# A change to a kernel

A Trainium2 kernel in raw Bass. Each change is traced through the code before it is run; then its result is given, and at the end why.

## The inputs

The reference program's inputs, by name, type and shape:

~~~text
x: float32 [4, 256, 256]
ctx_1024: float32 [4, 256, 128]
g_xattn: float32 [1]
g_ffn: float32 [1]
L0_xattn_in_proj_w: float32 [256, 128]
L0_xattn_conv_w: float32 [256, 1, 4]
L0_xattn_conv_b: float32 [256]
L0_xattn_x_proj_w: float32 [40, 256]
L0_xattn_dt_proj_w: float32 [256, 8]
L0_xattn_dt_proj_b: float32 [256]
L0_xattn_A_log: float32 [256, 16]
L0_xattn_D: float32 [256]
L0_ffn_w13: float32 [1408, 256]
L0_ffn_w2: float32 [256, 704]
L0_ffn_norm_w: float32 [704]
~~~

## The kernel

This version passes the check below. Parts that the changes do not touch are left out, as marked.

~~~python
import concourse.bass as bass
from concourse import mybir
from contextlib import ExitStack
fp32 = mybir.dt.float32
bf16 = mybir.dt.bfloat16
ALU = mybir.AluOpType
ACT = mybir.ActivationFunctionType
AX = mybir.AxisListType
P = 128
BATCH, L, DI = 4, 256, 256
DM = 128
NS, RANK, TAPS = 16, 8, 4
HALVES = DI // P
GN = 4
NG = NS // GN
HID = 704
HPAD = 768
FB = HPAD // P
UC = HID // 2
EPS = 1e-5
MAGIC = 1.5 * 2.0 ** 23
SMALL = 2.0 ** -8
CLAMP = 2.0 ** 60
BANK = 512
NWORK = 3
WARM = (8, 10)
NWP = 9
GT = 4
TICKS = GT * NG
CORE = [
# ... lines 31 to 34 left out
def tiles(b, i):
    return range(i, i + 1) if b == BATCH - 1 else range(HALVES)
def group(b, i):
    if b == BATCH - 1:
        return P * (i // 2), P, 2 * GN * (i % 2), 2 * GN
    return 0, L, GN * i, GN
def chain(b):
# ... lines 42 to 78 left out
    for i in range(HALVES):
        steps += [("iqT", i, "pe", 37.5 + i), ("iqT", i, "act", 38 + i), ("down", i, "pe", 39 + 0.5 * i),
                  ("final", i, "dve", 40 + 0.5 * i)]
    return steps
ONCE = [("warm", 0, "pe", -30), ("winT", 0, "pe", -29), ("winT", 0, "act", -28), ("xpwT", 0, "pe", -14.8),
        ("xpwT", 0, "act", -14.5), ("dtwT", 0, "pe", -14.4), ("dtwT", 0, "dve", -14), ("nega", 0, "act", -14.2),
        ("warm", 1, "pe", -13.5), ("diag", 0, "pool", -3)]
ONCE += [("sel", 0, "act", -16), ("xstat", 0, "dve", 1), ("xrs", 0, "act", 2), ("gates", 0, "dve", 3)]
for _i in range(NWP):
    ONCE += [("w", _i, "pe", _i - 12), ("w_hi", _i, "act", _i - 11), ("w_res", _i, "dve", _i - 10),
             ("w_mid", _i, "act", _i - 9), ("w_lo", _i, "pool", _i - 8)]
FILLS = {
    "winT": [("winT", "act")], "xpwT": [("xpwT", "act")], "dtwT": [("dtwT", "dve")], "w": [("w_res", "dve")],
    "ctxT": [("ctxT", "act")], "inproj": [("conv", "dve")], "xdbl": [("split", "dve")], "dtproj": [("absx", "act")],
    "yT": [("x1", "dve")], "xqT": [("xqT", "act")], "up": [("relu", "act"), ("gate", "dve")],
    "iqT": [("iqT", "act"), ("iqT", "act")], "down": [("final", "dve")],
}
def schedule():
    timed = [(t, name, e, 0, i) for name, i, e, t in ONCE]
    for b in range(BATCH):
        for name, i, e, t in chain(b):
            timed.append((TICKS * b + t, name, e, b, i))
        for g in range(NG):
            for name, e, t in CORE:
                timed.append((TICKS * b + GT * g + t, name, e, b, g))
    timed.sort(key=lambda s: s[0])
    return {e: [(name, b, i) for _, name, en, b, i in timed if en == e] for e in ("pe", "act", "dve", "pool")}
ORDER = schedule()
def number_banks():
    number = {}
    for name, b, i in ORDER["pe"]:
        for n in range(len(FILLS.get(name, []))):
            number[(name, b, i, n)] = len(number)
    by = [None] * len(number)
    for e in ("act", "dve"):
        count = 0
# ... lines 115 to 121 left out
WORK_AT, WORK_BY = number_banks()
def build(nc, a, out):
    ctx = ExitStack()
    with ctx:
        def sb(name, shape, dt=fp32):
            return ctx.enter_context(nc.sbuf_tensor(name, shape, dt))
        def sem(name):
            return ctx.enter_context(nc.semaphore(name))
# ... lines 130 to 147 left out
        normw = sb("normw", [P, HID])
# ... lines 149 to 164 left out
        du = sb("du", [P, 2, HALVES, L])
# ... lines 166 to 171 left out
        hb = sb("hb", [P, 3, HALVES, GN * L])
        cs = sb("cs", [P, 2, GN * L])
        edge = sb("edge", [P, HALVES, NS])
        carry = sb("carry", [P, HALVES, NS])
# ... lines 176 to 185 left out
        ru = sb("ru", [P, 2, HALVES, HPAD])
        gg = sb("gg", [P, 2, HALVES, HID])
        gw = sb("gw", [P, 2, HALVES, HID])
        ssq = sb("ssq", [P, BATCH, HALVES])
# ... lines 190 to 192 left out
        gam = sb("gam", [P, BATCH, HALVES])
        gc = sb("gc", [P, BATCH, HALVES])
        gos = sb("gos", [P, BATCH, HALVES])
        iqT = sb("iqT", [P, 2, HALVES, FB, P], bf16)
# ... lines 197 to 202 left out
        b_ps = ctx.enter_context(nc.psum_tensor("b_ps", [P, 2, BANK], fp32))
        c_ps = ctx.enter_context(nc.psum_tensor("c_ps", [P, 2, BANK], fp32))
        y_ps = ctx.enter_context(nc.psum_tensor("y_ps", [P, HALVES, L], fp32))
        w_ps = ctx.enter_context(nc.psum_tensor("w_ps", [P, NWORK, BANK], fp32))
        l_ctx0, l_ctx, l_win, l_conv, l_xpw, l_dtw, l_dtb, l_alog, l_x, l_w13, l_w2, l_nw, l_g, l_d = (
            sem(n) for n in ("l_ctx0", "l_ctx", "l_win", "l_conv", "l_xpw", "l_dtw", "l_dtb", "l_alog", "l_x",
                             "l_w13", "l_w2", "l_nw", "l_g", "l_d"))
# ... lines 210 to 212 left out
        pool_c = sem("pool_c")
        sel_ok = sem("sel_ok")
        work_full = sem("work_full")
        free = {"act": sem("work_free_act"), "dve": sem("work_free_dve")}
        winT_ok, dtwT_ok, nega_ok, gexp_ok = (sem(n) for n in ("winT_ok", "dtwT_ok", "nega_ok", "gexp_ok"))
        gates_ok, xmv_ok, xrs_ok = (sem(n) for n in ("gates_ok", "xmv_ok", "xrs_ok"))
        ctxT_ok, conv_e, clamp_ok, sig_ok, u_ok = (
            sem(n) for n in ("ctxT_ok", "conv_e", "clamp_ok", "sig_ok", "u_ok"))
        dtlow_ok, bcs_ok, abs_ok, q_ok, ql_ok, lw_ok, lns_ok, dt_ok, du_ok = (
            sem(n) for n in ("dtlow_ok", "bcs_ok", "abs_ok", "q_ok", "ql_ok", "lw_ok", "lns_ok", "dt_ok", "du_ok"))
        rr_ok, cubic_ok, soft_ok = (sem(n) for n in ("rr_ok", "cubic_ok", "soft_ok"))
        zn_ok, ze_ok, sz_ok = (sem(n) for n in ("zn_ok", "ze_ok", "sz_ok"))
        b_full, b_free, c_full, cs_ok = (sem(n) for n in ("b_full", "b_free", "c_full", "cs_ok"))
        dA_zero, dA_ok, scan_ok, hc_ok, red_ok = (sem(n) for n in ("dA_zero", "dA_ok", "scan_ok", "hc_ok", "red_ok"))
        edge_x, edge_ok, carry_ok, cut_ok = (sem(n) for n in ("edge_x", "edge_ok", "carry_ok", "cut_ok"))
        diag_ok, yz_ok = (sem(n) for n in ("diag_ok", "yz_ok"))
        fmv_ok, frs_ok, finv_ok, xqm_ok, xqT_ok = (
            sem(n) for n in ("fmv_ok", "frs_ok", "finv_ok", "xqm_ok", "xqT_ok"))
        gg_ok, gw_ok, ssq_ok = (sem(n) for n in ("gg_ok", "gw_ok", "ssq_ok"))
        gv_ok, grs_ok, iq_ok = (
            sem(n) for n in ("gv_ok", "grs_ok", "iq_ok"))
        stored = [sem("stored0"), sem("stored1")]
        whi_ok, wmid_ok, wlo_ok = (sem(n) for n in ("whi_ok", "wmid_ok", "wlo_ok"))
        block = ctx.enter_context(nc.Block())
        def bank(name, b, i, n=0):
            return w_ps[:, WORK_AT[(name, b, i, n)] % NWORK, :]
        def full(name, b, i, n=0):
            return WORK_AT[(name, b, i, n)] + 1
        def emptied(name, b, i, n=0):
            return WORK_BY[WORK_AT[(name, b, i, n)]][1]
        def tokens(b, i):
            return slice(P * tiles(b, i)[0], P * (tiles(b, i)[-1] + 1))
        def summed(b, i):
            return NG // 2 * (i + 1) if b == BATCH - 1 else NG
        def states(buf, b, i):
            return buf.rearrange("p (n l) -> p n l", l=group(b, i)[1])
        def wp_cols(i):
            if i < 6:
                kh, c0 = i // 3, (i % 3) * BANK
                n = min(BANK, 2 * HID - c0)
                return n, [w13T[:, s, kh, c0:c0 + n] for s in range(3)]
            c0 = (i - 6) * BANK
            return BANK, [w2T[:, s, c0:c0 + BANK] for s in range(3)]
        def products(eng, E, name, b, i):
            p = b % 2
            if name == "u":
                eng.wait_ge(sig_ok, b + 1)
                if b >= 2:
                    eng.wait_ge(yz_ok, b - 1)
                E.tensor_tensor(u[:, p], xc[:, :], sg[:, :], ALU.mult).then_inc(u_ok, 1)
            elif name == "cubic":
                eng.wait_ge(rr_ok, b + 1)
                E.tensor_tensor(rr[:, :], rr[:, :], q[:, :], ALU.mult).then_inc(cubic_ok, 1)
            elif name == "dtadd":
                eng.wait_ge(soft_ok, b + 1)
                eng.wait_ge(free["act"], emptied("dtproj", b, i))
                E.tensor_tensor(dt[:, p], xs[:, :], lw[:, :], ALU.add).then_inc(dt_ok, 1)
            elif name == "du":
                eng.wait_ge(dt_ok, b + 1)
                E.tensor_tensor(du[:, p], dt[:, p], u[:, p], ALU.mult).then_inc(du_ok, 1)
            elif name == "gated":
                eng.wait_ge(free["dve"], emptied("up", b, 2 * i + 1, 1))
                E.tensor_tensor(gg[:, p, i], gg[:, p, i], ru[:, p, i, 0:HID], ALU.mult).then_inc(gg_ok, 1)
                eng.wait_ge(gg_ok, HALVES * b + i + 1)
                if b + i == 0:
                    eng.wait_ge(l_nw, 16)
                E.tensor_tensor(gw[:, p, i], gg[:, p, i], normw[:, :], ALU.mult).then_inc(gw_ok, 1)
        @block.sync
        def _(sp):
            ctx_v = a["ctx_1024"].rearrange("b (h p) d -> p (b h) d", p=P)
            x_v = a["x"].rearrange("b (h p) l -> p b h l", p=P)
            xp = a["L0_xattn_x_proj_w"]
            def small(t, n):
                with nc.allow_non_contiguous_dma("one column of channels per half"):
                    return sp.dma_start(t[:, :], a["L0_xattn_" + n].rearrange("(h p) -> p h", p=P))
            sp.dma_start(ctx_in[:, 0:HALVES, :], ctx_v[:, 0:HALVES, :]).then_inc(l_ctx0, 16)
            sp.dma_start(win_in[:, :, :], a["L0_xattn_in_proj_w"].rearrange("(h p) d -> p h d", p=P)).then_inc(l_win, 16)
            sp.dma_start(convw[:, :, :], a["L0_xattn_conv_w"].rearrange("(h p) o k -> p h (o k)", p=P)).then_inc(l_conv, 16)
            small(convb, "conv_b").then_inc(l_conv, 16)
            sp.wait_ge(pool_k, 3)
            sp.dma_start(xpw_in[0:RANK, :], xp[0:RANK, :]).then_inc(l_xpw, 16)
            for r in range(1, 4):
                sp.dma_start(xpw_in[32 * r:32 * r + 2 * NS, :], xp[RANK:RANK + 2 * NS, :]).then_inc(l_xpw, 16)
            sp.dma_start(dtw_in[:, :, :], a["L0_xattn_dt_proj_w"].rearrange("(h p) r -> p h r", p=P)).then_inc(l_dtw, 16)
            small(dtb, "dt_proj_b").then_inc(l_dtb, 16)
            sp.dma_start(nega[:, :, :], a["L0_xattn_A_log"].rearrange("(h p) n -> p h n", p=P)).then_inc(l_alog, 16)
            sp.dma_start(w13_in[:, :, :], a["L0_ffn_w13"].rearrange("(t p) d -> p t d", p=P)).then_inc(l_w13, 16)
            sp.dma_start(w2_in[:, :, 0:HID], a["L0_ffn_w2"].rearrange("(h p) f -> p h f", p=P)).then_inc(l_w2, 16)
            sp.dma_start(ctx_in[:, HALVES:, :], ctx_v[:, HALVES:, :]).then_inc(l_ctx, 16)
            sp.dma_start(x[:, :], x_v).then_inc(l_x, 16)
            for i, n in enumerate(("g_xattn", "g_ffn")):
                sp.dma_start(gtmp[:, i:i + 1], a[n].unsqueeze(0).broadcast_to([P, 1])).then_inc(l_g, 16)
            small(dskip, "D").then_inc(l_d, 16)
            sp.dma_start(normw[:, :], a["L0_ffn_norm_w"].unsqueeze(0).broadcast_to([P, HID])).then_inc(l_nw, 16)
            out_v = out.rearrange("b (h p) d -> b h p d", p=P)
            for t in range(BATCH * HALVES):
                sp.wait_ge(free["dve"], emptied("down", t // HALVES, t % HALVES))
                sp.dma_start(out_v[t // HALVES, t % HALVES], fin[:, t % 2, :]).then_inc(stored[t % 2], 16)
            for t in range(2):
                sp.wait_ge(stored[t], 16 * BATCH * HALVES // 2)
        @block.gpsimd
        def _(pool):
            n = [0]
            def link(ins):
                n[0] += 1
                ins.then_inc(pool_c, 1)
                pool.wait_ge(pool_c, n[0])
            nc.gpsimd.memset(identf[:, :], 0.0).then_inc(pool_k, 1)
            nc.gpsimd.memset(pick[:, :], 0.0).then_inc(pool_k, 1)
            nc.gpsimd.memset(xpw_in[:, :], 0.0).then_inc(pool_k, 1)
            nc.gpsimd.memset(lnsmall[:, :], SMALL)
            pool.wait_ge(pool_k, 3)
            nc.gpsimd.affine_select(out=identf[:, :], in_=identf[:, :], compare_op=ALU.not_equal, fill=1.0, base=0,
                                    pattern=[[-1, P]], channel_multiplier=1).then_inc(pool_k, 1)
            for r in range(1, 4):
                link(nc.gpsimd.affine_select(out=pick[:, :], in_=pick[:, :], compare_op=ALU.not_equal, fill=1.0,
                                             base=-32 * r, pattern=[[-1, 2 * NS]], channel_multiplier=1))
            nc.gpsimd.memset(w2_in[:, :, HID:HPAD], 0.0).then_inc(pool_k, 1)
            nc.gpsimd.memset(dA[:, :, :, :, 0:1], 0.0).then_inc(dA_zero, 1)
            for name, b, i in ORDER["pool"]:
                p = b % 2
                k = b * NG + i
                if name in ("u", "cubic", "dtadd", "du", "gated"):
                    products(pool, nc.gpsimd, name, b, i)
                elif name == "sz":
                    pool.wait_ge(ze_ok, b + 1)
                    nc.gpsimd.tensor_tensor(ze[:, p], zn[:, :], ze[:, p], ALU.mult).then_inc(sz_ok, 1)
                elif name in ("out0", "out1"):
                    h = int(name[-1])
                    if h == 0:
                        pool.wait_ge(cs_ok, 2 * (k + 1))
                    pool.wait_ge(scan_ok, HALVES * k + h + 1)
                    if b == BATCH - 1 and i < 2:
                        s0, sn = group(b, i)[2:]
                        if i == 0 and h == 0:
                            pool.wait_ge(edge_ok, 1)
                        nc.gpsimd.tensor_tensor(carry[:, h, s0:s0 + sn], states(hb[:, k % 3, h], b, i)[:, :, P - 1],
                                                edge[:, h, s0:s0 + sn], ALU.mult).then_inc(carry_ok, 1)
                        pool.wait_ge(carry_ok, HALVES * i + h + 1)
                    nc.gpsimd.tensor_tensor(hb[:, k % 3, h], hb[:, k % 3, h], cs[:, k % 2], ALU.mult).then_inc(hc_ok, 1)
                elif name == "diag":
                    pool.wait_ge(l_d, 16)
                    for h in range(HALVES):
                        nc.gpsimd.tensor_scalar(diag[:, h], identf[:, :], dskip[:, h:h + 1], None,
                                                ALU.mult).then_inc(diag_ok, 1)
                elif name == "w_lo":
                    n_, parts = wp_cols(i)
                    pool.wait_ge(wmid_ok, i + 1)
                    nc.gpsimd.tensor_tensor(parts[2], wres[:, i % 3, 0:n_], parts[1], ALU.subtract).then_inc(wlo_ok, 1)
        @block.scalar
        def _(act):
            n = [0]
            act_fn = nc.scalar.activation
            def link(ins):
                n[0] += 1
                ins.then_inc(act_k, 1)
                act.wait_ge(act_k, n[0])
# ... lines 370 to 372 left out
            for name, b, i in ORDER["act"]:
                p = b % 2
                k = b * NG + i
                if name == "winT":
                    act.wait_ge(work_full, full("winT", 0, 0))
                    act_fn(winT[:, :], bank("winT", 0, 0)[:, 0:DI], ACT.Copy).then_inc(free["act"], 1)
                elif name == "xpwT":
                    act.wait_ge(work_full, full("xpwT", 0, 0))
                    act_fn(xpwT[:, :, :].rearrange("p h m -> p (h m)"), bank("xpwT", 0, 0)[:, 0:DI],
                           ACT.Copy).then_inc(free["act"], 1)
                elif name == "nega":
                    act.wait_ge(l_alog, 16)
# ... lines 385 to 388 left out
                elif name == "ctxT":
                    act.wait_ge(work_full, full("ctxT", b, i))
                    act_fn(ctxT[:, p], bank("ctxT", b, i)[:, 0:L], ACT.Copy).then_inc(free["act"], 1)
                elif name == "sigm0":
                    act.wait_ge(free["dve"], emptied("inproj", b, i))
                    act_fn(sg[:, :], xc[:, :], ACT.Exp, scale=-1.0).then_inc(conv_e, 1)
                elif name == "sigm1":
# ... lines 396 to 398 left out
                elif name == "absx":
# ... lines 400 to 406 left out
                    for h in range(HALVES):
                        last = act_fn(xs[:, h], d_ps[:, h], ACT.Relu, bias=dtb[:, h:h + 1])
                    last.then_inc(free["act"], 1)
                    act.wait_ge(abs_ok, b + 1)
                    act_fn(q[:, :], q[:, :], ACT.Exp, scale=-1.0).then_inc(q_ok, 1)
# ... lines 412 to 427 left out
                elif name in ("decay0", "decay1"):
# ... lines 429 to 432 left out
                    if k >= 2:
                        act.wait_ge(scan_ok, HALVES * (k - 2) + h + 1)
                    l0, ln, s0, sn = group(b, i)
                    dA_g = states(dA[:, k % 2, h].rearrange("p n l -> p (n l)"), b, i)
                    if b == BATCH - 1 and i < 2:
                        act_fn(dA_g[:, :, 0], pick[:, 0:sn], ACT.Copy, scale=0.0).then_inc(cut_ok, 1)
                    for s in range(sn):
                        last = act_fn(dA_g[:, s, 1:ln], dt[:, p, h, l0 + 1:l0 + ln], ACT.Exp,
                                      scale=nega[:, h, s0 + s:s0 + s + 1])
                    last.then_inc(dA_ok, 1)
                elif name == "edge":
                    act.wait_ge(edge_x, HALVES)
                    act_fn(edge[:, :, :], edge[:, :, :], ACT.Exp).then_inc(edge_ok, 1)
                elif name == "c_copy":
                    if k >= 2:
                        act.wait_ge(hc_ok, HALVES * (k - 1))
                    for c in range(2):
                        act.wait_ge(c_full, 2 * k + c + 1)
                        act_fn(cs[:, k % 2, c * BANK:(c + 1) * BANK], c_ps[:, c, :], ACT.Copy).then_inc(cs_ok, 1)
                elif name == "rs1":
                    act.wait_ge(fmv_ok, b + i + 1)
                    ts = slice(tiles(b, i)[0], tiles(b, i)[-1] + 1)
                    link(act_fn(frs[:, b, ts], fs[:, b, ts], ACT.Ln))
                    act_fn(fsd[:, b, ts], frs[:, b, ts], ACT.Exp, scale=0.5)
                    act_fn(frs[:, b, ts], frs[:, b, ts], ACT.Exp, scale=-0.5).then_inc(frs_ok, 1)
                elif name == "xqT":
                    act.wait_ge(work_full, full("xqT", b, i))
                    ts = slice(tiles(b, i)[0], tiles(b, i)[-1] + 1)
                    x_ps = bank("xqT", b, i).rearrange("p (k h t) -> p k h t", k=HALVES, h=HALVES)
                    act_fn(xqT[:, :, ts, :], x_ps[:, :, ts, :], ACT.Copy, bias=-MAGIC).then_inc(free["act"], 1)
                elif name == "relu":
                    h, c = i // 2, i % 2
                    act.wait_ge(work_full, full("up", b, i, 0))
                    act.wait_ge(finv_ok, b + 1 + (h if b == BATCH - 1 else 0))
                    act_fn(ru[:, p, h, c * UC:(c + 1) * UC], bank("up", b, i, 0)[:, 0:UC], ACT.Relu,
                           scale=finv[:, b, h:h + 1]).then_inc(free["act"], 1)
                elif name == "square":
                    act.wait_ge(gg_ok, HALVES * b + i + 1)
                    act_fn(ru[:, p, i, 0:HID], gg[:, p, i], ACT.Square, accum_out=ssq[:, b, i:i + 1]).then_inc(ssq_ok, 1)
                elif name == "rs2":
                    act.wait_ge(gv_ok, b + 1 + i)
                    hs = slice(i, i + 1) if b == BATCH - 1 else slice(0, HALVES)
                    link(act_fn(grs[:, b, hs], gv[:, b, hs], ACT.Ln))
                    act_fn(gsd[:, b, hs], grs[:, b, hs], ACT.Exp, scale=0.5)
                    act_fn(grs[:, b, hs], grs[:, b, hs], ACT.Exp, scale=-0.5).then_inc(grs_ok, 1)
                elif name == "iqT":
                    for c in range(2):
                        act.wait_ge(work_full, full("iqT", b, i, c))
                        act_fn(iqT[:, p, i, 3 * c:3 * c + 3, :].rearrange("p f t -> p (f t)"),
                               bank("iqT", b, i, c)[:, 0:3 * P], ACT.Copy, bias=-MAGIC).then_inc(free["act"], 1)
                elif name == "w_hi":
                    n_, parts = wp_cols(i)
                    act.wait_ge(work_full, full("w", 0, i))
                    act_fn(parts[0], bank("w", 0, i)[:, 0:n_], ACT.Copy).then_inc(whi_ok, 1)
                elif name == "w_mid":
                    n_, parts = wp_cols(i)
                    act.wait_ge(free["dve"], emptied("w", 0, i))
                    act_fn(parts[1], wres[:, i % 3, 0:n_], ACT.Copy).then_inc(wmid_ok, 1)
        @block.vector
        def _(dve):
            V = nc.vector
            n = [0]
            famx, gamx = {}, {}
            def link(ins):
                n[0] += 1
                ins.then_inc(dve_k, 1)
                dve.wait_ge(dve_k, n[0])
            def mark(ins):
                n[0] += 1
                ins.then_inc(dve_k, 1)
                return n[0]
            def newton(y, v, t):
                link(V.tensor_tensor(t, y, y, ALU.mult))
                link(V.tensor_tensor(t, t, v, ALU.mult))
                link(V.tensor_scalar(t, t, -0.5, 1.5, ALU.mult, ALU.add))
                link(V.tensor_tensor(y, y, t, ALU.mult))
            for name, b, i in ORDER["dve"]:
                p = b % 2
                k = b * NG + i
                if name in ("u", "cubic", "dtadd", "du", "gated"):
                    products(dve, V, name, b, i)
                elif name == "dtwT":
                    dve.wait_ge(work_full, full("dtwT", 0, 0))
                    V.tensor_copy(dtwT[:, :], bank("dtwT", 0, 0)[0:RANK, 0:DI]).then_inc(free["dve"], 1)
                elif name == "conv":
                    dve.wait_ge(work_full, full("inproj", b, i))
                    if b == 0:
                        dve.wait_ge(l_conv, 32)
                    h_ps = bank("inproj", b, i).rearrange("p (h l) -> p h l", h=HALVES)
                    at = [0] * HALVES
                    for h in range(HALVES):
                        at[h] = mark(V.tensor_scalar(xc[:, h], h_ps[:, h], convw[:, h, TAPS - 1:TAPS],
                                                     convb[:, h:h + 1], ALU.mult, ALU.add))
                    for s in range(1, TAPS):
                        for h in range(HALVES):
# ... lines 528 to 531 left out
                            if s < TAPS - 1 or h == 0:
                                at[h] = mark(last)
                    last.then_inc(free["dve"], 1)
                elif name == "clamp":
                    dve.wait_ge(conv_e, b + 1)
                    V.tensor_scalar(sg[:, :], sg[:, :], CLAMP, None, ALU.min).then_inc(clamp_ok, 1)
                elif name == "split":
                    x_ps = bank("xdbl", b, i)[:, 0:L]
                    dve.wait_ge(work_full, full("xdbl", b, i))
                    V.tensor_copy(dtlow[:, p], x_ps[0:RANK, :]).then_inc(dtlow_ok, 1)
                    link(V.tensor_copy(bcs[:, p], x_ps))
                    V.tensor_tensor(bcr[:, :], x_ps, bcs[:, p], ALU.subtract).then_inc(free["dve"], 1)
                    dve.wait_ge(free["dve"], emptied("xdbl", b, i))
                    link(V.tensor_copy(bcs[64:P, p], bcr[64:P, :]))
                    V.tensor_tensor(bcs[96:P, p], bcr[96:P, :], bcs[96:P, p], ALU.subtract).then_inc(bcs_ok, 1)
                elif name == "series":
                    dve.wait_ge(q_ok, b + 1)
                    V.tensor_scalar(lw[:, :], q[:, :], SMALL, None, ALU.max).then_inc(ql_ok, 1)
                    dve.wait_ge(ql_ok, b + 1)
                    link(V.tensor_scalar(q[:, :], q[:, :], SMALL, None, ALU.min))
# ... lines 552 to 561 left out
                elif name == "edge":
                    dve.wait_ge(nega_ok, 1)
                    dve.wait_ge(dt_ok, b + 1)
                    for h in range(HALVES):
                        V.tensor_scalar(edge[:, h], nega[:, h], dt[:, p, h, P:P + 1], None, ALU.mult).then_inc(edge_x, 1)
                elif name == "xstat":
                    dve.wait_ge(l_x, 16)
# ... lines 569 to 573 left out
                    dve.wait_ge(dve_k, at)
                    V.tensor_scalar(xt1[:, :], xmv[:, :, 1], EPS, None, ALU.add).then_inc(xmv_ok, 1)
                elif name == "gates":
                    dve.wait_ge(xrs_ok, 1)
# ... lines 578 to 589 left out
                elif name in ("mix0", "mix1"):
# ... lines 591 to 594 left out
                    if k >= 3:
                        dve.wait_ge(red_ok, HALVES * (k - 3) + h + 1)
                    l0, ln, s0, sn = group(b, i)
                    V.tensor_tensor(states(hb[:, k % 3, h], b, i), states(b_ps[:, :, :].rearrange("p c m -> p (c m)"), b, i),
                                    du[:, p, h, l0:l0 + ln].unsqueeze(1).broadcast_to([P, sn, ln]),
                                    ALU.mult).then_inc(b_free, 1)
                elif name in ("scan0", "scan1"):
                    h = int(name[-1])
                    if k == 0:
                        dve.wait_ge(dA_zero, 1)
                    dve.wait_ge(dA_ok, HALVES * k + h + 1)
                    dve.wait_ge(b_free, HALVES * k + h + 1)
                    if b == BATCH - 1 and i >= 2:
                        s0, sn = group(b, i)[2:]
                        first_col = states(hb[:, k % 3, h], b, i)[:, :, 0]
                        dve.wait_ge(carry_ok, HALVES * (i - 2) + h + 1)
                        link(V.tensor_tensor(first_col, first_col, carry[:, h, s0:s0 + sn], ALU.add))
                    V.tensor_tensor_scan(hb[:, k % 3, h], dA[:, k % 2, h].rearrange("p n l -> p (n l)"),
                                         hb[:, k % 3, h], 0.0, ALU.mult, ALU.add).then_inc(scan_ok, 1)
                elif name == "yz":
                    dve.wait_ge(red_ok, HALVES * (NG * b + summed(b, i)))
                    dve.wait_ge(sz_ok, b + 1)
                    l = tokens(b, i)
                    V.tensor_tensor(yz[:, p, :, l], y_ps[:, :, l], ze[:, p, :, l], ALU.mult).then_inc(yz_ok, 1)
                elif name == "x1":
# ... lines 620 to 622 left out
                    V.scalar_tensor_tensor(out=xb, in0=bank("yT", b, i)[:, 0:(t1 - t0) * DI], scalar=gates[:, 0:1], in1=xb,
                                           op0=ALU.mult, op1=ALU.add).then_inc(free["dve"], 1)
                    dve.wait_ge(free["dve"], emptied("yT", b, i))
                    for h in range(t0, t1):
                        at = mark(V.bn_stats(fstat[:, h], x[:, b, h]))
# ... lines 628 to 630 left out
                    dve.wait_ge(dve_k, at)
                    V.tensor_scalar(fs[:, b, t0:t1], fmv[:, b, t0:t1, 1], EPS, None, ALU.add).then_inc(fmv_ok, 1)
                    for h in range(t0, t1):
                        at = mark(V.tensor_scalar(xn[:, h], x[:, b, h], fmv[:, b, h, 0:1], None, ALU.subtract))
# ... lines 635 to 647 left out
                    V.tensor_tensor(finv[:, b, ts], fam[:, b, ts], frs[:, b, ts], ALU.mult).then_inc(finv_ok, 1)
                elif name == "gate":
                    h, c = i // 2, i % 2
                    dve.wait_ge(work_full, full("up", b, i, 1))
                    dve.wait_ge(free["act"], emptied("up", b, i, 0))
                    V.scalar_tensor_tensor(out=gg[:, p, h, c * UC:(c + 1) * UC], in0=bank("up", b, i, 1)[:, 0:UC],
                                           scalar=finv[:, b, h:h + 1], in1=ru[:, p, h, c * UC:(c + 1) * UC],
                                           op0=ALU.mult, op1=ALU.mult).then_inc(free["dve"], 1)
                elif name == "absmax":
                    dve.wait_ge(gw_ok, HALVES * b + i + 1)
                    at = mark(V.tensor_reduce(gam[:, b, i:i + 1], gw[:, p, i], AX.X, ALU.max, apply_absolute_value=True))
                    if b == BATCH - 1 or i == HALVES - 1:
                        hs = slice(i, i + 1) if b == BATCH - 1 else slice(0, HALVES)
                        dve.wait_ge(ssq_ok, HALVES * b + i + 1)
                        V.tensor_scalar(gv[:, b, hs], ssq[:, b, hs], 1.0 / HID, EPS, ALU.mult, ALU.add).then_inc(gv_ok, 1)
                        dve.wait_ge(dve_k, at)
                        gamx[b, i if b == BATCH - 1 else 0] = mark(V.tensor_scalar(gam[:, b, hs], gam[:, b, hs], 1.0 / 127.0, None, ALU.mult))
                elif name == "scale2":
                    hs = slice(i, i + 1) if b == BATCH - 1 else slice(0, HALVES)
                    dve.wait_ge(grs_ok, b + 1 + i)
                    dve.wait_ge(dve_k, gamx[b, i])
                    link(V.scalar_tensor_tensor(out=gt[:, b, hs], in0=gsd[:, b, hs], scalar=1e-5 / 127.0,
                                                in1=gam[:, b, hs], op0=ALU.mult, op1=ALU.max))
                    link(V.reciprocal(gc[:, b, hs], gt[:, b, hs]))
                    if b == 0:
                        link(V.memset(ru[:, :, :, HID:HPAD], MAGIC))
                elif name == "outscale":
                    hs = slice(i, i + 1) if b == BATCH - 1 else slice(0, HALVES)
                    newton(grs[:, b, hs], gv[:, b, hs], gos[:, b, hs])
                    link(V.scalar_tensor_tensor(out=gos[:, b, hs], in0=gt[:, b, hs], scalar=gates[:, 1:2],
                                                in1=grs[:, b, hs], op0=ALU.mult, op1=ALU.mult))
                elif name == "quant2":
                    V.tensor_scalar(ru[:, p, i, 0:HID], gw[:, p, i], gc[:, b, i:i + 1], MAGIC, ALU.mult, ALU.add).then_inc(iq_ok, 1)
                elif name == "final":
                    t = HALVES * b + i
# ... lines 683 to 685 left out
                    V.scalar_tensor_tensor(out=fin[:, t % 2], in0=bank("down", b, i)[:, 0:L], scalar=gos[:, b, i:i + 1],
                                           in1=x[:, b, i], op0=ALU.mult, op1=ALU.add).then_inc(free["dve"], 1)
                elif name == "w_res":
                    n_, parts = wp_cols(i)
# ... lines 690 to 692 left out
                    V.tensor_tensor(wres[:, i % 3, 0:n_], bank("w", 0, i)[:, 0:n_], parts[0],
                                    ALU.subtract).then_inc(free["dve"], 1)
        @block.tensor
        def _(pe):
            T = nc.tensor
            def claim(name, b, i, n=0):
                w = WORK_AT[(name, b, i, n)]
                if w >= NWORK:
                    who, count = WORK_BY[w - NWORK]
                    pe.wait_ge(free[who], count)
                return bank(name, b, i, n)
            for name, b, i in ORDER["pe"]:
# ... lines 705 to 731 left out
                elif name == "ctxT":
                    pe.wait_ge(l_ctx0 if b == 0 else l_ctx, 16)
                    ps = claim(name, b, i)
                    for h in range(HALVES):
                        last = T.transpose(ps[:, h * P:(h + 1) * P], ctx_in[:, HALVES * b + h, :], identf[:, :])
                    last.then_inc(work_full, 1)
                elif name == "inproj":
                    pe.wait_ge(free["act"], emptied("ctxT", b, i))
                    if b == 0:
                        pe.wait_ge(free["act"], emptied("winT", 0, 0))
                    ps = claim(name, b, i)
                    for h in range(HALVES):
                        last = T.matmul(ps[:, h * L:(h + 1) * L], winT[:, h * P:(h + 1) * P], ctxT[:, p], start=True, stop=True)
                    last.then_inc(work_full, 1)
                elif name == "xdbl":
                    pe.wait_ge(u_ok, b + 1)
                    if b == 0:
                        pe.wait_ge(free["act"], emptied("xpwT", 0, 0))
                    ps = claim(name, b, i)
                    for h in range(HALVES):
                        last = T.matmul(ps[:, 0:L], xpwT[:, h], u[:, p, h], start=(h == 0), stop=(h == HALVES - 1))
                    last.then_inc(work_full, 1)
                elif name == "dtproj":
                    pe.wait_ge(dtlow_ok, b + 1)
                    if b == 0:
                        pe.wait_ge(free["dve"], emptied("dtwT", 0, 0))
                    ps = claim(name, b, i)
                    for h in range(HALVES):
# ... lines 760 to 773 left out
                elif name == "bc_c":
# ... lines 775 to 778 left out
                    for c in range(2):
                        if k:
                            pe.wait_ge(cs_ok, 2 * (k - 1) + c + 1)
                        for s in range(sn // 2):
                            last = T.matmul(c_ps[:, c, s * ln:(s + 1) * ln], sel[:, NS + s0 + sn // 2 * c + s],
# ... lines 784 to 789 left out
                        pe.wait_ge(yz_ok, b + i)
                    pe.wait_ge(u_ok, b + 1)
                    l = tokens(b, i)
                    for h in range(HALVES):
                        T.matmul(y_ps[:, h, l], diag[:, h], u[:, p, h, l], start=(h == 0), stop=False,
                                 skip_group_check=True)
                elif name in ("sum0", "sum1"):
                    h = int(name[-1])
                    l0, ln, s0, sn = group(b, i)
                    pe.wait_ge(hc_ok, HALVES * k + h + 1)
                    for s in range(sn):
                        last = T.matmul(y_ps[:, h, l0:l0 + ln], identf[:, :], hb[:, k % 3, h, s * ln:(s + 1) * ln],
                                        start=False, stop=(s0 + s == NS - 1), skip_group_check=True)
                    last.then_inc(red_ok, 1)
                elif name == "yT":
                    pe.wait_ge(yz_ok, b + i + 1)
                    ps = claim(name, b, i)
                    for n, t in enumerate(tiles(b, i)):
                        for h in range(HALVES):
# ... lines 809 to 819 left out
                elif name == "up":
                    h, c = i // 2, i % 2
                    pe.wait_ge(free["act"], emptied("xqT", b, h if b == BATCH - 1 else 0))
                    if b == 0 and i == 0:
                        pe.wait_ge(wlo_ok, NWP)
                    for j in range(2):
                        ps = claim(name, b, i, j)
                        c0 = j * HID + c * UC
                        for kh in range(HALVES):
                            for s in range(3):
                                last = T.matmul(ps[:, 0:UC], xqT[:, kh, h, :], w13T[:, s, kh, c0:c0 + UC],
                                                start=(kh == 0 and s == 0), stop=(kh == 1 and s == 2))
                        last.then_inc(work_full, 1)
                elif name == "iqT":
                    pe.wait_ge(iq_ok, HALVES * b + i + 1)
                    for c in range(2):
                        ps = claim(name, b, i, c)
                        for f in range(3):
                            last = T.transpose(ps[:, f * P:(f + 1) * P], ru[:, p, i, (3 * c + f) * P:(3 * c + f + 1) * P],
                                               identf[:, :])
                        last.then_inc(work_full, 1)
                elif name == "down":
                    ps = claim(name, b, i)
                    pe.wait_ge(free["act"], emptied("iqT", b, i, 1))
                    for f in range(FB):
                        for s in range(3):
                            last = T.matmul(ps[:, 0:DI], iqT[:, p, i, f, :], w2T[:, s, f * DI:(f + 1) * DI],
                                            start=(f == 0 and s == 0), stop=(f == FB - 1 and s == 2))
                    last.then_inc(work_full, 1)
                elif name == "w":
                    ps = claim(name, b, i)
                    if i < 6:
                        pe.wait_ge(l_w13, 16)
                        kh, t0 = i // 3, (i % 3) * 4
                        for t in range(t0, min(t0 + 4, 11)):
                            last = T.transpose(ps[:, (t - t0) * P:(t - t0 + 1) * P], w13_in[:, t, kh * P:(kh + 1) * P],
                                               identf[:, :])
                    else:
                        pe.wait_ge(l_w2, 16)
                        pe.wait_ge(pool_k, 5)
# ... lines 860 to 863 left out
def kernel(**inputs):
# ... lines 865 to 869 left out
    for name, v in inputs.items():
        v = np.ascontiguousarray(v)
        arrays["in_" + name] = v
        args[name] = nc.dram_tensor("in_" + name, v.shape, mybir.dt.from_np(v.dtype), kind="ExternalInput").ap()
    out = nc.dram_tensor("out", (BATCH, L, DI), fp32, kind="ExternalOutput").ap()
# ... lines 875 to 878 left out
~~~

## The check

Each version is built for the chip and then run in the instruction-level simulator with its race detector on. The run must end, and the outputs must be finite and agree with the reference within bounds. A version can fail by a data race, a semaphore race, a deadlock, NaN or inf, wrong values, a read of memory that it has not written, or a refusal by the build. The simulator fills memory that was never written with NaN and refuses most reads of bytes that still belong to an earlier tile.

## Change 1, to the kernel above

~~~diff
--- before.py
+++ after.py
@@ -87,6 +87,8 @@
 for _i in range(NWP):
     ONCE += [("w", _i, "pe", _i - 12), ("w_hi", _i, "act", _i - 11), ("w_res", _i, "dve", _i - 10),
              ("w_mid", _i, "act", _i - 9), ("w_lo", _i, "pool", _i - 8)]
+OUT_END = (BATCH - 1, NG - 1, 1)
+PRODUCTS = ("u", "cubic", "dtadd", "du", "out0", "out1", "gated")
 FILLS = {
     "winT": [("winT", "act")], "xpwT": [("xpwT", "act")], "dtwT": [("dtwT", "dve")], "w": [("w_res", "dve")],
     "ctxT": [("ctxT", "act")], "inproj": [("conv", "dve")], "xdbl": [("split", "dve")], "dtproj": [("absx", "act")],
@@ -100,6 +102,8 @@
             timed.append((TICKS * b + t, name, e, b, i))
         for g in range(NG):
             for name, e, t in CORE:
+                if (b, g) == OUT_END[:2] and name == "out1":
+                    e = "dve"
                 timed.append((TICKS * b + GT * g + t, name, e, b, g))
     timed.sort(key=lambda s: s[0])
     return {e: [(name, b, i) for _, name, en, b, i in timed if en == e] for e in ("pe", "act", "dve", "pool")}
@@ -223,12 +227,14 @@
         rr_ok, cubic_ok, soft_ok = (sem(n) for n in ("rr_ok", "cubic_ok", "soft_ok"))
         zn_ok, ze_ok, sz_ok = (sem(n) for n in ("zn_ok", "ze_ok", "sz_ok"))
         b_full, b_free, c_full, cs_ok = (sem(n) for n in ("b_full", "b_free", "c_full", "cs_ok"))
-        dA_zero, dA_ok, scan_ok, hc_ok, red_ok = (sem(n) for n in ("dA_zero", "dA_ok", "scan_ok", "hc_ok", "red_ok"))
+        dA_zero, dA_ok, scan_ok, red_ok = (sem(n) for n in ("dA_zero", "dA_ok", "scan_ok", "red_ok"))
+        hc_ok = [sem("hc_ok0"), sem("hc_ok1")]
+        hc_end = sem("hc_end")
         edge_x, edge_ok, carry_ok, cut_ok = (sem(n) for n in ("edge_x", "edge_ok", "carry_ok", "cut_ok"))
         diag_ok, yz_ok = (sem(n) for n in ("diag_ok", "yz_ok"))
         fmv_ok, frs_ok, finv_ok, xqm_ok, xqT_ok = (
             sem(n) for n in ("fmv_ok", "frs_ok", "finv_ok", "xqm_ok", "xqT_ok"))
-        gg_ok, gw_ok, ssq_ok = (sem(n) for n in ("gg_ok", "gw_ok", "ssq_ok"))
+        gg_ok, gw_ok, ssq_ok = ([sem(n + str(t)) for t in range(HALVES)] for n in ("gg_ok", "gw_ok", "ssq_ok"))
         gv_ok, grs_ok, iq_ok = (
             sem(n) for n in ("gv_ok", "grs_ok", "iq_ok"))
         stored = [sem("stored0"), sem("stored1")]
@@ -260,6 +266,18 @@
                 if b >= 2:
                     eng.wait_ge(yz_ok, b - 1)
                 E.tensor_tensor(u[:, p], xc[:, :], sg[:, :], ALU.mult).then_inc(u_ok, 1)
+            elif name in ("out0", "out1"):
+                k, h = b * NG + i, int(name[-1])
+                eng.wait_ge(cs_ok, 2 * (k + 1))
+                eng.wait_ge(scan_ok, HALVES * k + h + 1)
+                if b == BATCH - 1 and i < 2:
+                    s0, sn = group(b, i)[2:]
+                    eng.wait_ge(edge_ok, 1)
+                    E.tensor_tensor(carry[:, h, s0:s0 + sn], states(hb[:, k % 3, h], b, i)[:, :, P - 1],
+                                    edge[:, h, s0:s0 + sn], ALU.mult).then_inc(carry_ok, 1)
+                    eng.wait_ge(carry_ok, HALVES * i + h + 1)
+                E.tensor_tensor(hb[:, k % 3, h], hb[:, k % 3, h], cs[:, k % 2],
+                                ALU.mult).then_inc(hc_end if (b, i, h) == OUT_END else hc_ok[h], 1)
             elif name == "cubic":
                 eng.wait_ge(rr_ok, b + 1)
                 E.tensor_tensor(rr[:, :], rr[:, :], q[:, :], ALU.mult).then_inc(cubic_ok, 1)
@@ -272,11 +290,10 @@
                 E.tensor_tensor(du[:, p], dt[:, p], u[:, p], ALU.mult).then_inc(du_ok, 1)
             elif name == "gated":
                 eng.wait_ge(free["dve"], emptied("up", b, 2 * i + 1, 1))
-                E.tensor_tensor(gg[:, p, i], gg[:, p, i], ru[:, p, i, 0:HID], ALU.mult).then_inc(gg_ok, 1)
-                eng.wait_ge(gg_ok, HALVES * b + i + 1)
-                if b + i == 0:
-                    eng.wait_ge(l_nw, 16)
-                E.tensor_tensor(gw[:, p, i], gg[:, p, i], normw[:, :], ALU.mult).then_inc(gw_ok, 1)
+                E.tensor_tensor(gg[:, p, i], gg[:, p, i], ru[:, p, i, 0:HID], ALU.mult).then_inc(gg_ok[i], 1)
+                eng.wait_ge(gg_ok[i], b + 1)
+                eng.wait_ge(l_nw, 16)
+                E.tensor_tensor(gw[:, p, i], gg[:, p, i], normw[:, :], ALU.mult).then_inc(gw_ok[i], 1)
         @block.sync
         def _(sp):
             ctx_v = a["ctx_1024"].rearrange("b (h p) d -> p (b h) d", p=P)
@@ -332,24 +349,11 @@
             for name, b, i in ORDER["pool"]:
                 p = b % 2
                 k = b * NG + i
-                if name in ("u", "cubic", "dtadd", "du", "gated"):
+                if name in PRODUCTS:
                     products(pool, nc.gpsimd, name, b, i)
                 elif name == "sz":
                     pool.wait_ge(ze_ok, b + 1)
                     nc.gpsimd.tensor_tensor(ze[:, p], zn[:, :], ze[:, p], ALU.mult).then_inc(sz_ok, 1)
-                elif name in ("out0", "out1"):
-                    h = int(name[-1])
-                    if h == 0:
-                        pool.wait_ge(cs_ok, 2 * (k + 1))
-                    pool.wait_ge(scan_ok, HALVES * k + h + 1)
-                    if b == BATCH - 1 and i < 2:
-                        s0, sn = group(b, i)[2:]
-                        if i == 0 and h == 0:
-                            pool.wait_ge(edge_ok, 1)
-                        nc.gpsimd.tensor_tensor(carry[:, h, s0:s0 + sn], states(hb[:, k % 3, h], b, i)[:, :, P - 1],
-                                                edge[:, h, s0:s0 + sn], ALU.mult).then_inc(carry_ok, 1)
-                        pool.wait_ge(carry_ok, HALVES * i + h + 1)
-                    nc.gpsimd.tensor_tensor(hb[:, k % 3, h], hb[:, k % 3, h], cs[:, k % 2], ALU.mult).then_inc(hc_ok, 1)
                 elif name == "diag":
                     pool.wait_ge(l_d, 16)
                     for h in range(HALVES):
@@ -445,7 +449,8 @@
                     act_fn(edge[:, :, :], edge[:, :, :], ACT.Exp).then_inc(edge_ok, 1)
                 elif name == "c_copy":
                     if k >= 2:
-                        act.wait_ge(hc_ok, HALVES * (k - 1))
+                        for h in range(HALVES):
+                            act.wait_ge(hc_ok[h], k - 1)
                     for c in range(2):
                         act.wait_ge(c_full, 2 * k + c + 1)
                         act_fn(cs[:, k % 2, c * BANK:(c + 1) * BANK], c_ps[:, c, :], ACT.Copy).then_inc(cs_ok, 1)
@@ -467,8 +472,9 @@
                     act_fn(ru[:, p, h, c * UC:(c + 1) * UC], bank("up", b, i, 0)[:, 0:UC], ACT.Relu,
                            scale=finv[:, b, h:h + 1]).then_inc(free["act"], 1)
                 elif name == "square":
-                    act.wait_ge(gg_ok, HALVES * b + i + 1)
-                    act_fn(ru[:, p, i, 0:HID], gg[:, p, i], ACT.Square, accum_out=ssq[:, b, i:i + 1]).then_inc(ssq_ok, 1)
+                    act.wait_ge(gg_ok[i], b + 1)
+                    act_fn(ru[:, p, i, 0:HID], gg[:, p, i], ACT.Square,
+                           accum_out=ssq[:, b, i:i + 1]).then_inc(ssq_ok[i], 1)
                 elif name == "rs2":
                     act.wait_ge(gv_ok, b + 1 + i)
                     hs = slice(i, i + 1) if b == BATCH - 1 else slice(0, HALVES)
@@ -509,7 +515,7 @@
             for name, b, i in ORDER["dve"]:
                 p = b % 2
                 k = b * NG + i
-                if name in ("u", "cubic", "dtadd", "du", "gated"):
+                if name in PRODUCTS:
                     products(dve, V, name, b, i)
                 elif name == "dtwT":
                     dve.wait_ge(work_full, full("dtwT", 0, 0))
@@ -654,14 +660,14 @@
                                            scalar=finv[:, b, h:h + 1], in1=ru[:, p, h, c * UC:(c + 1) * UC],
                                            op0=ALU.mult, op1=ALU.mult).then_inc(free["dve"], 1)
                 elif name == "absmax":
-                    dve.wait_ge(gw_ok, HALVES * b + i + 1)
+                    dve.wait_ge(gw_ok[i], b + 1)
                     at = mark(V.tensor_reduce(gam[:, b, i:i + 1], gw[:, p, i], AX.X, ALU.max, apply_absolute_value=True))
                     if b == BATCH - 1 or i == HALVES - 1:
                         hs = slice(i, i + 1) if b == BATCH - 1 else slice(0, HALVES)
-                        dve.wait_ge(ssq_ok, HALVES * b + i + 1)
+                        dve.wait_ge(ssq_ok[i], b + 1)
                         V.tensor_scalar(gv[:, b, hs], ssq[:, b, hs], 1.0 / HID, EPS, ALU.mult, ALU.add).then_inc(gv_ok, 1)
                         dve.wait_ge(dve_k, at)
-                        gamx[b, i if b == BATCH - 1 else 0] = mark(V.tensor_scalar(gam[:, b, hs], gam[:, b, hs], 1.0 / 127.0, None, ALU.mult))
+                        gamx[b, hs.start] = mark(V.tensor_scalar(gam[:, b, hs], gam[:, b, hs], 1.0 / 127.0, None, ALU.mult))
                 elif name == "scale2":
                     hs = slice(i, i + 1) if b == BATCH - 1 else slice(0, HALVES)
                     dve.wait_ge(grs_ok, b + 1 + i)
@@ -796,7 +802,10 @@
                 elif name in ("sum0", "sum1"):
                     h = int(name[-1])
                     l0, ln, s0, sn = group(b, i)
-                    pe.wait_ge(hc_ok, HALVES * k + h + 1)
+                    if (b, i, h) == OUT_END:
+                        pe.wait_ge(hc_end, 1)
+                    else:
+                        pe.wait_ge(hc_ok[h], k + 1)
                     for s in range(sn):
                         last = T.matmul(y_ps[:, h, l0:l0 + ln], identf[:, :], hb[:, k % 3, h, s * ln:(s + 1) * ln],
                                         start=False, stop=(s0 + s == NS - 1), skip_group_check=True)
@@ -840,8 +849,9 @@
                         last.then_inc(work_full, 1)
                 elif name == "down":
                     ps = claim(name, b, i)
-                    pe.wait_ge(free["act"], emptied("iqT", b, i, 1))
                     for f in range(FB):
+                        if f % 3 == 0:
+                            pe.wait_ge(free["act"], emptied("iqT", b, i, f // 3))
                         for s in range(3):
                             last = T.matmul(ps[:, 0:DI], iqT[:, p, i, f, :], w2T[:, s, f * DI:(f + 1) * DI],
                                             start=(f == 0 and s == 0), stop=(f == FB - 1 and s == 2))
~~~

### Trace

1. Hunks in order.
 - Constants: `OUT_END = (3, 3, 1)` and `PRODUCTS` are added.
 - `schedule`: `out1` of batch 3, group 3 goes to "dve".
 - Semaphores: `hc_ok` becomes a list of two, `hc_end` is new, and `gg_ok`, `gw_ok`, `ssq_ok` become lists of two.
 - `products`: gains `out0`/`out1`, touching `hb`, `cs`, `carry`, `edge`.
 - `gated`: indexed semaphores, and the `l_nw` wait on every call.
 - Pool loop: the old `out0`/`out1` block is removed.
 - ACT: `c_copy` waits on both `hc_ok[h]`; `square` uses `gg_ok[i]` and `ssq_ok[i]`.
 - DVE: `PRODUCTS` dispatch; `absmax` uses indexed waits; the `gamx` key becomes `hs.start`.
 - PE: `sum0`/`sum1` wait on `hc_ok[h]` or `hc_end`; `down` waits for iqT in two parts.

2. Names. `sem("hc_ok0")`, `sem("hc_end")` and `sem(n + str(t))` give distinct strings. The three lists unpack into three names. `products` reads `hb`, `cs`, `carry` and `edge`, all created earlier in `build`, and `states` is defined before it. The printed semaphores stay below the 256 on the core, of which some are reserved. No printed use of the four changed names is left unindexed.

3. Values of `hc_ok`. Pool runs out0 for k = 0..15 and out1 for k = 0..14. So `hc_ok[0]` ends at 16 and `hc_ok[1]` at 15, while `hc_end` ends at 1 from DVE. PE waits are `hc_ok[h] >= k + 1`: k=0 asks 1, k=7 asks 8, and k=15 with h=0 asks 16. The one wait that would ask 16 of `hc_ok[1]` is k=15, h=1, and it takes the branch `pe.wait_ge(hc_end, 1)`. Every value is reachable, and each semaphore has one incrementing engine.

4. Does `c_copy` still protect `cs`? It overwrites slot k % 2, last read by both outs of k-2. `act.wait_ge(hc_ok[h], k - 1)` asks 1 at k=2, 6 at k=7 and 14 at k=15. A value of k-1 in each half means groups 0..k-2 are done. The last asks 14 of a semaphore that reaches 15, so the moved out1 is not needed. That protection is the same as `HALVES * (k - 1)` gave.

5. The moved instruction: b=3, i=3, h=1, k=15. It waits `cs_ok >= 32` and `scan_ok >= 32`. ACT gives two `cs_ok` per group, 32 after k=15; DVE gives two `scan_ok` per group, 32 after scan1 of k=15. It reads and writes `hb[:, 0, 1]` and reads `cs[:, 1]`. The same-engine read after scan1's write is covered by the `scan_ok` wait, which the Trainium skill's VectorE page requires because the pipeline drain alone does not make it safe. Both inputs and the output are full-partition SBUF fp32 tensors of 1024 elements starting at partition 0. So the operands are legal and neither input starts in another quadrant.

6. Who else touches `hb[:, 0, 1]`? sum1 of k=12 read it; mix1 of k=15 waited `red_ok >= 2*12 + 2 = 26`, which is sum1 of k=12. The scan follows mix through `b_free`. The only later reader is sum1 of k=15, behind `hc_end`. No later group writes `hb` or `cs`, so no overwrite needed Pool's last increment. The next DVE consumer, yz(3,1), waits `red_ok >= 2 * (12 + 4) = 32`, which comes after PE's sum1.

7. Can DVE block itself? out1 sits in DVE's queue at its old nominal time. If scan1 of the same group, or DVE work needed by c_copy(15), came later, DVE would stop for ever. The CORE entries and most of `chain` are not printed, so the relative ticks cannot be read. In the printed part ticks follow producers to consumers: iqT PE at 37.5, ACT at 38, down at 39, final at 40. The new wait's inputs are PE's c bank, ACT's copy and DVE's own scan. Nothing printed puts any of them after out1. This remains a small residual risk, not a finding.

8. The carry branch in `products`. For b=3, i=0 and 1 it waits `edge_ok >= 1`, then increments `carry_ok` and waits `2*i + h + 1`: 1, 2, 3, 4. All four run on Pool, since OUT_END has i=3. The read of column P-1 precedes the overwrite of `hb` by that wait. The DVE scans of i=2,3 wait `2*(i-2) + h + 1`, again 1..4. The old code waited for `cs_ok` only at h=0; now both halves wait for the same value, so this is only stricter.

9. `gated`. For each half the n-th call increments `gg_ok[i]` once and waits b+1: batch 0 asks 1, batch 2 asks 3, batch 3 asks 4. `square` waits the same before it overwrites `ru[:, p, i]`, which the first product read. `gw_ok[i]` reaches b+1 for absmax of the same half. The `l_nw >= 16` wait is met by the one load of `normw` and remains met afterwards. Which engine each `gated` uses is in unprinted `chain` lines and is not altered here.

10. Does absmax lose a wait for half 0? For b < 3 the `gv` instruction at i=1 reads `ssq[:, b, 0:2]` but waits only `ssq_ok[1] >= b + 1`. The old total 2b+2 counted both squares. The question is whether square(b,0) is complete when square(b,1) increments. Both are ACT instructions. The Trainium skill's PSUM page gives ScalarE's queue as strict FIFO and says that an engine-attached update fires on instruction completion; its TensorE page likewise calls ACT strict FIFO. So square(b,1)'s increment follows square(b,0)'s write, provided half 0 was issued first. The passing code leans on this too: `gsd` is written by an activation with no increment and read by DVE after the next one's `grs_ok`. A detector that respects the queue order sees `ssq[:, b, 0]` as ordered.

11. Follow-on users of that edge. quant2(b,0) overwrites `ru[:, p, 0, 0:HID]`, which square(b,0) wrote. DVE first passes `grs_ok >= b + 1`, incremented by ACT after `gv_ok`, later in ACT's queue than both squares. gate(b+2, h) overwrites `gg[:, p, h]`, read by square(b,h) and by the gw product. DVE has waited `gw_ok[0]` and `gw_ok[1]` in the two absmax calls and passed the ACT edge. For b=3, `hs` is one half and the wait is `ssq_ok[i] >= 4`, exactly that half.

12. The `gamx` key. For b < 3 `hs.start` is 0, for b = 3 it is i. This equals the former expression, so `gamx[b, i]` in scale2 finds the same entries.

13. `down`. FB is 6, so the waits are at f=0 (n=0) and f=3 (n=1). ACT's copy n=c writes `iqT[:, p, i, 3c:3c+3, :]`, so f=0..2 reads part 0 and f=3..5 reads part 1. Each `then_inc(free["act"], 1)` is on its own copy, and `emptied` returns that copy's count. Could PE's writes into the down bank meet ACT's read of iqT bank n=1? If down is numbered just after it, the three banks are w, w+1, w+2 mod 3, all distinct. If it is numbered farther on, `claim` waits for the release of w-3 first, which chains back through each bank. The accumulation starts once with `start=(f == 0 and s == 0)`, and the mid-group wait clears nothing. A later rewrite of this `iqT` slot two batches on follows `work_full` from PE instructions issued after this down.

14. Weighing. Counts agree at the first, middle and last group, the moved product is bracketed by `cs_ok`, `scan_ok` and `hc_end`, and the split semaphores keep the edges of the single ones. The riskiest new access is the `gv` read of `ssq[:, b, 0]` behind `ssq_ok[1]` alone, closed by `accum_out=ssq[:, b, i:i + 1]).then_inc(ssq_ok[i], 1)` in ACT's FIFO order. The unprinted ticks around out1 of the last group leave a small chance of deadlock. The forecast is that the version passes.

Verdict before the run: it passes the check (chance of passing: 86 in 100).

### Result

The version passed the check.

## Why change 1 passed

A near version failed with a semaphore race:

~~~text
SemaphoreRace: DVE (I-1583) increments semaphore 158:hc_ok1 from 15 to 16 and is not ordered after PE (I-2618)'s wait for it >= 15, which can be met by Pool (I-293) (incremented it to 15) and also by this update: on hardware the wait may pass after either.
~~~

From that version to this one:

~~~diff
--- before.py
+++ after.py
@@ -88,4 +88,5 @@
     ONCE += [("w", _i, "pe", _i - 12), ("w_hi", _i, "act", _i - 11), ("w_res", _i, "dve", _i - 10),
              ("w_mid", _i, "act", _i - 9), ("w_lo", _i, "pool", _i - 8)]
+OUT_END = (BATCH - 1, NG - 1, 1)
 PRODUCTS = ("u", "cubic", "dtadd", "du", "out0", "out1", "gated")
 FILLS = {
@@ -102,5 +103,5 @@
         for g in range(NG):
             for name, e, t in CORE:
-                if (b, g, name) == (BATCH - 1, NG - 1, "out1"):
+                if (b, g) == OUT_END[:2] and name == "out1":
                     e = "dve"
                 timed.append((TICKS * b + GT * g + t, name, e, b, g))
@@ -229,4 +230,5 @@
         dA_zero, dA_ok, scan_ok, red_ok = (sem(n) for n in ("dA_zero", "dA_ok", "scan_ok", "red_ok"))
         hc_ok = [sem("hc_ok0"), sem("hc_ok1")]
+        hc_end = sem("hc_end")
         edge_x, edge_ok, carry_ok, cut_ok = (sem(n) for n in ("edge_x", "edge_ok", "carry_ok", "cut_ok"))
         diag_ok, yz_ok = (sem(n) for n in ("diag_ok", "yz_ok"))
@@ -275,5 +277,6 @@
                                     edge[:, h, s0:s0 + sn], ALU.mult).then_inc(carry_ok, 1)
                     eng.wait_ge(carry_ok, HALVES * i + h + 1)
-                E.tensor_tensor(hb[:, k % 3, h], hb[:, k % 3, h], cs[:, k % 2], ALU.mult).then_inc(hc_ok[h], 1)
+                E.tensor_tensor(hb[:, k % 3, h], hb[:, k % 3, h], cs[:, k % 2],
+                                ALU.mult).then_inc(hc_end if (b, i, h) == OUT_END else hc_ok[h], 1)
             elif name == "cubic":
                 eng.wait_ge(rr_ok, b + 1)
@@ -800,5 +803,8 @@
                     h = int(name[-1])
                     l0, ln, s0, sn = group(b, i)
-                    pe.wait_ge(hc_ok[h], k + 1)
+                    if (b, i, h) == OUT_END:
+                        pe.wait_ge(hc_end, 1)
+                    else:
+                        pe.wait_ge(hc_ok[h], k + 1)
                     for s in range(sn):
                         last = T.matmul(y_ps[:, h, l0:l0 + ln], identf[:, :], hb[:, k % 3, h, s * ln:(s + 1) * ln],
~~~

The easiest break was the moved `out1` of the last group (k = 15). DVE now runs it, while Pool runs `out1` for k = 0..14.

In the near version both incremented `hc_ok[1]`. The message has DVE (I-1583) take it from 15 to 16, unordered after PE's wait (I-2618) for 15, which Pool (I-293) met. By the counts in the code these are `out1` of k = 15, `sum1` of k = 14 (it waits for k + 1 = 15) and `out1` of k = 14.

The moved product waits `cs_ok` 32 and `scan_ok` 32. ACT's last `c_copy` waits only for `hc_ok[h]` 14. Nothing printed makes DVE wait for Pool's fifteenth `out1`. DVE's increment could therefore be the one that makes 15, and PE would sum `hb` slot 2 before Pool had multiplied it (not run).

The deciding rule comes from the message: a wait must not be one that can also be met by a different increment, ordered after neither the wait nor the increments it counts. The line that keeps it is `.then_inc(hc_end if (b, i, h) == OUT_END else hc_ok[h], 1)`, paired with `pe.wait_ge(hc_end, 1)`. `hc_ok[1]` now has Pool alone as writer and ends at 15, and `hc_end` has one increment and one wait.

The trace in hindsight. The forecast was right. Step 3 decided it: Pool alone takes `hc_ok[1]` to 15, DVE alone sets `hc_end` to 1, and "Every value is reachable, and each semaphore has one incrementing engine". That is the property the near version lacked. Step 14 ranked the `ssq[:, b, 0]` read as riskiest instead, although the near version's fault lay at the moved product. Step 7 rested on unprinted CORE and `chain` ticks; steps 9 and 10 on unprinted `chain` order. The result settles for the checker that the moved `out1` does not deadlock and that the `ssq` read behind `ssq_ok[1]` is ordered. It settles neither for the chip.

To carry over. When the last instruction of a counted series moves to another engine, list every wait on its semaphore below the final value and check whether the new engine's increment can come before the increments that such a wait counts. If it can, a separate semaphore for the moved instruction and its one consumer removes the ambiguity.
